# A change to a kernel

A Trainium2 kernel in raw Bass. Each change is traced through the code before it is run; then its result is given, and at the end why.

## The inputs

From the reference program:

~~~python
kernel_name = 'mk_lm_tower_d2_tok_ids768_r4_53eee7'
~~~

The reference program's inputs, by name, type and shape:

~~~text
x: int32 [16, 128]
mask_BS_i1_0: int32 [16, 128]
L0_tok_tok_table: float32 [30522, 192]
L0_tok_seg_table: float32 [2, 192]
L0_tok_pos_table: float32 [128, 192]
L0_tok_gamma: float32 [192]
L0_tok_beta: float32 [192]
L0_attn_w_norm1: float32 [192]
L0_attn_W_in: float32 [384, 192]
L0_attn_W_gate: float32 [384, 192]
L0_attn_W_xproj: float32 [128, 384]
L0_attn_W_dt: float32 [384, 96]
L0_attn_b_dt: float32 [384]
L0_attn_A_log: float32 [384, 16]
L0_attn_D_skip: float32 [384]
L0_attn_W_out: float32 [192, 384]
L0_attn_w_ffn_norm: float32 [192]
L0_attn_W_up: float32 [512, 192]
L0_attn_W_gate_ffn: float32 [512, 192]
L0_attn_W_down: float32 [192, 512]
L0_ffn_W1: float32 [8, 768, 192]
L0_ffn_b1: float32 [8, 768]
L0_ffn_W2: float32 [8, 192, 768]
L0_ffn_b2: float32 [8, 192]
L0_ffn_Wr1: float32 [192, 192]
L0_ffn_br1: float32 [192]
L0_ffn_Wr2: float32 [8, 192]
L0_ffn_br2: float32 [8]
L1_attn_c_attn_w: float32 [192, 576]
L1_attn_c_attn_b: float32 [576]
L1_attn_c_proj_w: float32 [192, 192]
L1_attn_c_proj_b: float32 [192]
L1_ffn_gate_w: float32 [16, 192]
L1_ffn_w1: float32 [16, 512, 192]
L1_ffn_w2: float32 [16, 192, 512]
L1_ffn_w3: float32 [16, 512, 192]
L1_ffn_sw1: float32 [1024, 192]
L1_ffn_sw2: float32 [192, 1024]
L1_ffn_sw3: float32 [1024, 192]
~~~

## The kernel

This version passes the check below. Parts that the changes do not touch are left out, as marked.

~~~python
from contextlib import ExitStack
import concourse.bass as bass
from concourse import mybir
F32 = mybir.dt.float32
I32 = mybir.dt.int32
BF16 = mybir.dt.bfloat16
ACT = mybir.ActivationFunctionType
ALU = mybir.AluOpType
AXX = mybir.AxisListType.X
ds = bass.ds
P = 128
B = 16
D = 192
KH = 96
# ... lines 15 to 21 left out
EF0, EF1 = 6, 4
# ... lines 23 to 30 left out
NB0, NB1 = blocks_needed(E0), blocks_needed(E1)
REG = (B + 1) * P
# ... lines 33 to 40 left out
V_N1, V_NF, V_BR1, V_BDT, V_DSK, V_BQK, V_ALOG, V_END = 0, 2, 4, 6, 9, 12, 18, 18 + DG * NST
def tower(nc, tok, seg, tok_tab, seg_tab, pos_tab, consts, rows, cols, w_in, w_gate, w_x, w_dt, w_out,
          w_up, w_gf, w_down, w_r1, w_r2, w_qk, w_v, w_proj, w_g, w_s1, w_s3, w_s2, e0_in, e0_out, e1_in, e1_out,
          out):
    with ExitStack() as ctx:
        def sb(name, shape, dt=F32):
            return ctx.enter_context(nc.sbuf_tensor(name, shape, dt))
        def sem(name):
            return ctx.enter_context(nc.semaphore(name))
        ps = ctx.enter_context(nc.psum_tensor("ps", [P, 8, 512], F32))
        sorted_rows = [nc.dram_tensor(f"sorted{n}", (ne * REG + P, D), F32, kind="Internal").ap() for n, ne in ((0, E0), (1, E1))]
        expert_rows = [nc.dram_tensor(f"expert{n}", (nb * P, D), F32, kind="Internal").ap() for n, nb in ((0, NB0), (1, NB1))]
        h_rows = sb("h_rows", [P, B, D])
        x_rows = sb("x_rows", [P, B, D])
        tok_i = sb("tok_i", [P, B], I32)
        seg_i = sb("seg_i", [P, B], I32)
        cst = sb("cst", [P, C_END])
        row = sb("row", [P, R_END])
        col = sb("col", [P, V_END])
        pos = sb("pos", [P, D])
        sel = sb("sel", [KH, 32], BF16)
        wreg = sb("wreg", [P, 7936])
        def carve(shapes):
            out, at = [], 0
            for parts, *dims in shapes:
                n = 1
                for d in dims:
                    n *= d
                ap = wreg[0:parts, at:at + n]
                out.append(ap.rearrange("p (a b) -> p a b", a=dims[0]) if len(dims) == 2 else ap)
                at += n
            return out
        win, wgate, wx, wdt, wout, wup, wgf, wdown, wr1, diag_d, neg_a = carve([
            (KH, 2, DG * P), (KH, 2, DG * P), (P, DG, P), (KH, DG * P), (P, DG, D), (KH, 2, FF0 * P),
            (KH, 2, FF0 * P), (P, FF0, D), (KH, 2, D), (P, DG, P), (P, DG, NST)])
        wqk, wv, wproj, ws1, ws3, ws2 = carve([
            (KH, 2, 6 * P), (KH, 2, D), (KH, 2, D), (KH, 2, SF * P), (KH, 2, SF * P), (P, SF, D)])
# ... lines 78 to 84 stand in the diff
        nr = sb("nr", [P, CT, D])
        xT = sb("xT", [KH, 2, CN])
        nrF = sb("nrF", [P, CT, D])
        xTF = sb("xTF", [KH, 2, CN])
        x_rms = sb("x_rms", [P, B])
        st = sb("st", [P, 2 * CT, 6])
        mv = sb("mv", [P, 2 * CT, 2])
        vv, vh, yy, tt = [sb(n, [P, 2 * CT]) for n in ("vv", "vh", "yy", "tt")]
        ti = sb("ti", [P, 2 * CT], I32)
        arena = sb("arena", [P, 13 * 1536 + FF0 * CN])
        def part(n, words, parts=P):
            return arena[0:parts, n:n + words]
        def wide(n):
            return part(n * 1536, 1536).rearrange("p (g t) -> p g t", g=DG)
        zT, dtT, uT, tA = wide(0), wide(1), wide(2), wide(3)
        dec, bxs, hid, hc = [wide(4), wide(5)], wide(6), [wide(7), wide(8)], [wide(9), wide(10)]
        dtN, yT = wide(11), wide(12)
        actT0 = part(13 * 1536, FF0 * CN).rearrange("p (f t) -> p f t", f=FF0)
        bcs = ew_in_all[0][:, :].rearrange("p (k r t) -> p k r t", k=2, r=2)
        dti = xTF[:, 0, :]
        BC = slice(KH, P)
        nrF_flat = nrF[BC, :, :].rearrange("p j d -> p (j d)")
        bc_r = nrF_flat[:, 0:CN]
        bc_b = nrF_flat[:, CN:CN + CN // 2].bitcast(BF16)
        bc_p = sb("bc_p", [KH, CN], BF16)
        bc_n = sb("bc_n", [KH, CN], BF16)
        g1 = part(0, B * D).rearrange("p (t d) -> p t d", t=B)
        g2 = part(B * D, B * D).rearrange("p (t d) -> p t d", t=B)
        ar = er
        qkT = part(6144, 6 * CN).rearrange("p (f t) -> p f t", f=6)
        vr = part(9216, CT * H * (HD + 1)).rearrange("p (t h d) -> p t h d", t=CT, h=H)
        sm = [part(n, H * P).rearrange("p (b a k) -> p b a k", b=4, a=3) for n in (10240, 13824)]
        pT = [part(n, H * P).rearrange("p (h q) -> p h q", h=H) for n in (11776, 15360)]
        xTS = xTF
# ... lines 119 to 124 stand in the diff
        yb = [part(8704 + 256 * k, D) for k in range(2)]
        sc1 = sb("sc1", [P, B, E1])
        sc0 = sc1[:, :, 0:E0]
        hot_all = [sb(f"hot{r}", [P, B * E1]) for r in range(2)]
        row_f = sb("row_f", [P, 2, B])
        row_i = sb("row_i", [P, 2, B], I32)
        seen_all = sb("seen", [P, E1])
        best = sb("best", [P, 2, B])
        gate_w = sb("gate_w", [P, 2, B])
        pos_i = sb("pos_i", [P, 2, B], I32)
        eid = sb("eid", [1, NB1], I32)
        rid = sb("rid", [1, NB1], I32)
        zid = sb("zid", [1, E1], I32)
        zero = sb("zero", [P, D])
        def rt(n, words=256):
            return ew_in_all[1][:, 256 * n:256 * n + words]
        def rb(n, words=256):
            return part(9216 + 256 * n, words)
        def tiles_by(words, t0, nt, ne):
            return words[:, t0 * ne:(t0 + nt) * ne].rearrange("p (t e) -> p t e", e=ne)
        ident = cst[:, C_ID:C_ID + P]
        bproj_b = row[:, R_BP:R_BP + D].rearrange("p (a d) -> p a d", a=1).broadcast_to((P, CT, D))
        s_idx, s_sm, s_wa, s_wb = sem("s_idx"), sem("s_sm"), sem("s_wa"), sem("s_wb")
        s_emb = [sem(f"s_emb{c}") for c in range(3)]
        s_cst, s_neg = sem("s_cst"), sem("s_neg")
        s_fsum, s_fn, s_femb = sem("s_fsum"), sem("s_fn"), sem("s_femb")
        s_hn, s_hnT, s_xT = sem("s_hn"), sem("s_hnT"), sem("s_xT")
        s_z, s_gate, s_sig, s_zs = sem("s_z"), sem("s_gate"), sem("s_sig"), sem("s_zs")
        s_xd, s_dti, s_bcp, s_dt, s_spf, s_sp = [sem(n) for n in ("s_xd", "s_dti", "s_bcp", "s_dt", "s_spf", "s_sp")]
        s_step, s_bch = sem("s_step"), sem("s_bch")
        s_cb, s_bfree, s_cfree = sem("s_cb"), sem("s_bfree"), sem("s_cfree")
        s_decfree, s_cbfree = sem("s_decfree"), sem("s_cbfree")
        s_dec, s_scan, s_cs, s_hc, s_sumd = sem("s_dec"), sem("s_scan"), sem("s_cs"), sem("s_hc"), sem("s_sumd")
        s_y, s_yT, s_op, s_opr = sem("s_y"), sem("s_yT"), sem("s_op"), sem("s_opr")
        s_hf, s_hfT, s_fT = sem("s_hf"), sem("s_hfT"), sem("s_fT")
        s_gu, s_sl, s_act, s_dn = sem("s_gu"), sem("s_sl"), sem("s_act"), sem("s_dn")
        s_xn, s_xnT, s_rT, s_r1, s_hr, s_sc, s_ch = [sem(n) for n in ("s_xn", "s_xnT", "s_rT", "s_r1", "s_hr", "s_sc", "s_ch")]
# ... lines 162 to 172 stand in the diff
        s_ybf = [[sem(f"s_ybf_{m}{k}") for k in range(2)] for m in range(2)]
        s_yo = [[sem(f"s_yo_{m}{k}") for k in range(2)] for m in range(2)]
        s_g = [sem(f"s_g{m}") for m in range(2)]
        t_xn, t_xnT, t_xT, t_qk, t_qkT, t_v, t_vr = [sem(n) for n in ("t_xn", "t_xnT", "t_xT", "t_qk", "t_qkT", "t_v", "t_vr")]
        t_s, t_ms, t_sm, t_p, t_pt, t_pT, t_o, t_or = [sem(n) for n in ("t_s", "t_ms", "t_sm", "t_p", "t_pt", "t_pT", "t_o", "t_or")]
        t_oT, t_oTs, t_pr, t_fn, t_fnT, t_fT = [sem(n) for n in ("t_oT", "t_oTs", "t_pr", "t_fn", "t_fnT", "t_fT")]
        t_rs, t_rsr, t_g, t_u, t_sl, t_act, t_dn, t_ch = [sem(n) for n in ("t_rs", "t_rsr", "t_g", "t_u", "t_sl", "t_act", "t_dn", "t_ch")]
        s_fin, s_out = sem("s_fin"), sem("s_out")
        ctx.enter_context(nc.allow_non_contiguous_dma("small vectors"))
        block = ctx.enter_context(nc.Block())
        leave_at = dict(out=0, rows=2, turn=2, xT=3, mlp=(8, 9, 9, 10), silu=(9, 9, 10, 10), act=(9, 9, 10, 10),
                        down=11, norm=12, turn_again=13, rT=13, router=13, relu=14, scores=14, take_scores=15)
        leave_early = dict(out=0, rows=2, turn=2, xT=3, mlp=(3, 4, 5, 6), silu=(4, 5, 6, 7), act=(4, 5, 6, 7),
                           down=8, norm=10, turn_again=11, rT=11, router=11, relu=12, scores=12, take_scores=13)
        LAST = NCH - 1
        HT, HN = CT // 2, CN // 2
        def half_cols(x):
            return slice(x * HN, (x + 1) * HN)
        mixed_banks = [(2, 3), (4, 5), (6, 7), (0, 0), (0, 0), (0, 0), (0, 0), (0, 1)]
        last_banks = [(0, 1), (2, 3), (4, 5)] * 2 + [(0, 1), (2, 3)]
        qk_order = (4, 5, 0, 1, 2, 3)
        @block.sync
        def _(sp):
            sp.dma_start(tok_i[:, :], tok).then_inc(s_idx, 16)
            sp.dma_start(seg_i[:, :], seg).then_inc(s_idx, 16)
            small = [(pos[:, :], pos_tab), (row[:, :], rows.broadcast_to((P, R_END))), (col[:, :], cols), (cst[:, :], consts)]
            first = [(win, w_in), (wgate, w_gate), (wx, w_x),
                     (wdt, w_dt), (wout, w_out), (wup, w_up), (wgf, w_gf),
                     (wdown, w_down), (wr1, w_r1), (wr2[:, :, :], w_r2), (wg[:, :, :], w_g)]
            later = [(wqk, w_qk), (wv, w_v), (wproj, w_proj),
                     (ws1, w_s1), (ws3, w_s3), (ws2, w_s2)]
            for dst, src in small:
                sp.dma_start(dst, src).then_inc(s_sm, 16)
            for dst, src in first:
                sp.dma_start(dst, src).then_inc(s_wa, 16)
            def expert_loads(m, ne, nb, t_in, t_out, n_in, n_out):
                sp.wait_ge(s_zid[m], 1)
                sp.dma_start(sorted_rows[m][ne * REG:ne * REG + P, :], zero[:, :]).then_inc(s_zero[m], 16)
                with sp.Fori(0, ne // 2) as e:
                    at = [sp.value_load(zid[0:1, ds(e * 2 + k, 1)], min_val=0, max_val=ne * REG - P) for k in range(2)]
                    for r in at:
                        sp.dma_start(sorted_rows[m][ds(r, P), :], zero[:, :]).then_inc(s_zero[m], 16)
# ... lines 215 to 237 stand in the diff
            expert_loads(0, E0, NB0, e0_in, e0_out, 2 * EF0 * P, EF0 * D + EF0 + D)
            expert_loads(1, E1, NB1, e1_in, e1_out, 4 * EF1 * P, EF1 * D)
            for c in range(NCH):
                sp.wait_ge(s_fin, c + 1)
                sp.dma_start(out[c * CT:(c + 1) * CT].rearrange("t p d -> p t d"), h_rows[:, c * CT:(c + 1) * CT, :])\
                  .then_inc(s_out, 16)
            sp.wait_ge(s_out, NCH * 16)
        @block.gpsimd
        def _(pool):
            pool.wait_ge(s_idx, 32)
            def embed(c):
                for t in range(c * CT, (c + 1) * CT):
                    pool.indirect_dma_start(h_rows[:, t, :], None, tok_tab, bass.IndirectOffsetOnAxis(tok_i[:, t:t + 1], 0))\
                        .then_inc(s_emb[min(c, 2)], 16)
                    pool.indirect_dma_start(x_rows[:, t, :], None, seg_tab, bass.IndirectOffsetOnAxis(seg_i[:, t:t + 1], 0))\
                        .then_inc(s_emb[min(c, 2)], 16)
            def spread_row(ap, n):
                return ap.rearrange("p (a d) -> p a d", a=1).broadcast_to((P, n * CT, D))
            def embed_sum(c, n):
                pool.wait_ge(s_emb[c], n * 2 * CT * 16)
                h = h_rows[:, c * CT:(c + n) * CT, :]
                pool.tensor_tensor(h, h, x_rows[:, c * CT:(c + n) * CT, :], ALU.add)
                pool.drain()
                pool.tensor_tensor(h, h, spread_row(pos[:, :], n), ALU.add)
                pool.drain().then_inc(s_fsum, n)
            def embed_affine(c, n):
                pool.wait_ge(s_fn, c + n)
                h = h_rows[:, c * CT:(c + n) * CT, :]
                pool.tensor_tensor(h, h, spread_row(row[:, R_GAM:R_GAM + D], n), ALU.mult)
                pool.drain()
                pool.tensor_tensor(h, h, spread_row(row[:, R_BET:R_BET + D], n), ALU.add)
                pool.drain().then_inc(s_femb, n)
            def scatter(m, n, t0, nt):
                pool.wait_ge(s_row[m], n)
                for t in range(t0, t0 + nt):
                    for r in range(2):
                        pool.indirect_dma_start(sorted_rows[m], bass.IndirectOffsetOnAxis(row_i[:, r, t:t + 1], 0),
# ... lines 275 to 297 left out
            pool.sem_inc(s_cfree, 2)
            scan_chunk(0, True)
            with pool.Fori(1, NCH) as i:
                scan_chunk(i, False)
            def store_blocks(m, nb):
                with pool.Fori(0, nb // 2) as i:
                    for k in range(2):
                        pool.wait_ge(s_yb[m], i * 2 + k + 1)
                        pool.nop(nofuse=True)
                        pool.dma_start(expert_rows[m][ds((i * 2 + k) * P, P), :], yb[k]).then_inc(s_yo[m][k], 16)
                        pool.wait_ge(s_yo[m][k], i * 16 + 16)
                        pool.nop(nofuse=True)
                        pool.drain().then_inc(s_ybf[m][k], 1)
            def gather(m, nb):
                pool.wait_ge(s_gw[m], 1)
                for k in range(2):
                    pool.wait_ge(s_yo[m][k], 16 * (nb // 2))
# ... lines 315 to 320 left out
            for m, nb, parts in ((0, NB0, ((1, 0, 8), (2, 8, 4), (3, 12, 4))), (1, NB1, ((1, 0, 12), (2, 12, 4)))):
                for n, t0, nt in parts:
                    scatter(m, n, t0, nt)
                store_blocks(m, nb)
                gather(m, nb)
        @block.scalar
        def _(act):
# ... lines 328 to 336 left out
            def enter_parts(c):
                for g in range(DG):
                    act.wait_ge(s_dt, c * DG + g + 1)
                    bdt = col[:, V_BDT + g:V_BDT + g + 1]
                    act.activation(tA[:, g, :], ps[:, 5 + g, :], ACT.Abs, bias=bdt)
                    act.activation(dtN[:, g, :], ps[:, 5 + g, :], ACT.Relu, bias=bdt)
# ... lines 343 to 346 left out
            def enter_ln():
                act.activation(tA, tA, ACT.Ln, bias=1.0)
# ... lines 349 to 357 left out
            def leave_router(c):
                act.wait_ge(s_r1, c + 1)
                for k in range(2):
                    act.activation(xT[:, k, :], ps[0:KH, 5 + k, :], ACT.Relu, bias=col[0:KH, V_BR1 + k:V_BR1 + k + 1])
                act.drain().then_inc(s_hr, 1)
            def scan_chunk(i, first, last):
# ... lines 364 to 370 left out
                at = leave_early if last else leave_at
                if first:
                    keep_rows(0)
                for s in range(NST):
# ... lines 375 to 398 left out
                    if not first:
                        leave_silu(i - 1, [f for f in range(FF0) if at["silu"][f] == s])
                        if s == at["relu"]:
                            leave_router(i - 1)
            def take_y(c):
                act.wait_ge(s_y, c + 1)
                act.activation(yT, ps[:, 2:5, :], ACT.Copy).then_inc(s_yT, 1)
            act.sem_inc(s_cbfree, 1)
            enter_gates(0, (0, 1, 2))
            enter_low(0)
            enter_parts(0)
            enter_exp()
            enter_ln()
            take_steps(0)
            scan_chunk(0, True, False)
            with act.Fori(1, NCH - 1) as i:
                scan_chunk(i, False, False)
            scan_chunk(NCH - 1, False, True)
            take_y(NCH - 1)
            def half_silu(x, f):
                act.wait_ge(s_gu, LAST * FF0 + x * FF0 + f + 1)
                act.activation(actT0[:, f, half_cols(x)], ps[:, 4 * x + f % 2, 0:HN], ACT.Silu).then_inc(s_sl, 1)
            def half_router(x):
                act.wait_ge(s_r1, LAST + x + 1)
                for k in range(2):
                    act.activation(xT[:, k, half_cols(x)], ps[0:KH, 4 * x + 2, k * HN:(k + 1) * HN], ACT.Relu,
                                   bias=col[0:KH, V_BR1 + k:V_BR1 + k + 1])
                act.drain().then_inc(s_hr, 1)
            for x in range(2):
                for f in range(FF0):
                    half_silu(x, f)
            half_router(0)
            half_router(1)
            def route_exp(m, ne):
                act.wait_ge(s_dl[m], 1)
                act.activation(rb(3, B), rb(2, B), ACT.Exp)
                if m:
# ... lines 436 to 448 stand in the diff
                act.activation(actT1[:, f, :], ps[:, banks[f][0], :], ACT.Silu).then_inc(t_sl, 1)
            def attention_chunk(i, first):
                if not first:
                    shared_silu(i - 1, 0, mixed_banks)
                    shared_silu(i - 1, 1, mixed_banks)
                for n, f in enumerate(qk_order):
                    act.wait_ge(t_qk, i * 6 + n + 1)
                    act.activation(qkT[:, f, :], ps[:, 2 + f, :], ACT.Identity, bias=col[:, V_BQK + f:V_BQK + f + 1])\
                        .then_inc(t_qkT, 1)
                if not first:
                    shared_silu(i - 1, 2, mixed_banks)
                for t in range(CT):
                    act.wait_ge(t_sm, i * CT + t + 1)
                    act.activation(sm[t % 2], sm[t % 2], ACT.Exp, scale=HD ** -0.5)
                    act.drain().then_inc(t_p, 1)
                    if not first:
                        shared_silu(i - 1, 3 + t, mixed_banks)
                    if t >= 2:
                        act.wait_ge(t_o, i * CT + t - 1)
                    for a, bank in ((0, 6), (1, 7), (2, 6)):
                        act.wait_ge(t_pt, (i * CT + t) * 3 + a + 1)
                        act.activation(pT[t % 2][:, 4 * a:4 * a + 4, :], ps[:, bank, :].rearrange("p (h q) -> p h q", h=4), ACT.Copy)\
                            .then_inc(t_pT, 1)
                if not first:
                    shared_silu(i - 1, 7, mixed_banks)
            attention_chunk(0, True)
            with act.Fori(1, NCH) as i:
                attention_chunk(i, False)
            for f in range(3):
                shared_silu(NCH - 1, f, last_banks)
            route_exp(1, E1)
            for f in range(3, SF):
                shared_silu(NCH - 1, f, last_banks)
            with act.Fori(0, NB1 // 2) as i:
                for k in range(2):
                    act.wait_ge(s_bh[1], i * 2 + k + 1)
                    act.activation(hbT[k][:, 0:EF1, :], ps[:, 1 + 2 * k, :].rearrange("p (f t) -> p f t", f=EF1), ACT.Silu)
                    act.drain().then_inc(s_bg, 1)
        @block.tensor
        def _(pe):
# ... lines 489 to 493 left out
            def accumulate(o, pairs):
                for n, (lhs, rhs) in enumerate(pairs):
                    last = pe.matmul(o, lhs, rhs, start=(n == 0), stop=(n == len(pairs) - 1))
                return last
# ... lines 498 to 511 left out
            def enter_in(c, g, after=None):
# ... lines 513 to 519 left out
                accumulate(ps[:, (5, 7, 6)[g], :], [(wgate[:, k, m], xTF[:, k, :]) for k in range(2)]).then_inc(s_gate, 1)
                if g:
                    pe.wait_ge(s_sig, c * DG + g)
                accumulate(ps[:, (6, 5, 7)[g], :], [(win[:, k, m], xTF[:, k, :]) for k in range(2)]).then_inc(s_z, 1)
            def enter_low(c):
                pe.wait_ge(s_zs, c * DG + DG)
                accumulate(ps[:, 5, :], [(wx[:, g, :], zT[:, g, :]) for g in range(DG)]).then_inc(s_xd, 1)
# ... lines 527 to 531 left out
            def leave_out(c):
                pe.wait_ge(s_yT, c + 1)
                for j in range(CT):
                    last = accumulate(row_slot(5, j), [(yT[:, g, j * P:(j + 1) * P], wout[:, g, :]) for g in range(DG)])
# ... lines 536 to 539 left out
            def leave_mlp(c, f):
# ... lines 541 to 545 left out
                accumulate(ps[:, (5, 7, 6, 5)[f], :], [(wgf[:, k, m], xT[:, k, :]) for k in range(2)])
                if f:
                    pe.wait_ge(s_sl, c * FF0 + f)
                accumulate(ps[:, (6, 5, 7, 6)[f], :], [(wup[:, k, m], xT[:, k, :]) for k in range(2)]).then_inc(s_gu, 1)
            def leave_down(c):
                pe.wait_ge(s_act, c * FF0 + FF0)
                for j in range(CT):
                    o = ps[:, (7, 5)[j // 2], (j % 2) * D:(j % 2 + 1) * D]
                    last = accumulate(o, [(actT0[:, f, j * P:(j + 1) * P], wdown[:, f, :]) for f in range(FF0)])
# ... lines 555 to 558 left out
            def leave_router(c):
                pe.wait_ge(s_rT, c + 1)
                for f in range(2):
                    last = accumulate(ps[0:KH, 5 + f, :], [(wr1[:, k, f * KH:(f + 1) * KH], xT[:, k, :]) for k in range(2)])
                last.then_inc(s_r1, 1)
            def leave_scores(c):
                pe.wait_ge(s_hr, c + 1)
                for j in range(CT):
                    last = accumulate(ps[:, 7, j * E0:(j + 1) * E0], [(xT[:, k, j * P:(j + 1) * P], wr2[:, k, :]) for k in range(2)])
# ... lines 568 to 574 left out
            def scan_chunk(i, first, last):
                at = leave_early if last else leave_at
# ... lines 577 to 580 left out
                for s in range(NST):
# ... lines 582 to 585 left out
                    if not first and s == at["out"]:
# ... lines 587 to 591 left out
                    if not first and s == at["turn"]:
# ... lines 593 to 604 left out
                    if not first:
                        for f in range(FF0):
                            if s == at["mlp"][f]:
# ... lines 608 to 610 left out
                        if s == at["down"]:
                            leave_down(i - 1)
                        if s == at["turn_again"]:
                            leave_turn_again(i - 1)
                        if s == at["router"]:
                            leave_router(i - 1)
                        if s == at["scores"]:
# ... lines 618 to 627 left out
            pe.sem_inc(s_sumd, 2)
# ... lines 629 to 639 left out
            with pe.Fori(1, NCH - 1) as i:
                scan_chunk(i, False, False)
            scan_chunk(NCH - 1, False, True)
            def half_out(x):
                pe.wait_ge(s_yT, NCH)
                for j in range(HT):
                    t = slice((HT * x + j) * P, (HT * x + j + 1) * P)
                    last = accumulate(ps[:, 4 * x, j * D:(j + 1) * D], [(yT[:, g, t], wout[:, g, :]) for g in range(DG)])
# ... lines 648 to 655 left out
            def half_mlp(x, f):
# ... lines 657 to 661 left out
                accumulate(ps[:, 4 * x + f % 2, 0:HN], [(wgf[:, k, m], xT[:, k, half_cols(x)]) for k in range(2)])
                accumulate(ps[:, 4 * x + 2 + f % 2, 0:HN], [(wup[:, k, m], xT[:, k, half_cols(x)]) for k in range(2)])\
                    .then_inc(s_gu, 1)
            def half_down(x):
                pe.wait_ge(s_act, (LAST + x) * FF0 + FF0)
                for j in range(HT):
                    t = slice((HT * x + j) * P, (HT * x + j + 1) * P)
                    last = accumulate(ps[:, 4 * x, j * D:(j + 1) * D], [(actT0[:, f, t], wdown[:, f, :]) for f in range(FF0)])
                last.then_inc(s_dn, 1)
            def half_router(x):
                pe.wait_ge(s_rT, LAST + x + 1)
                for k in range(2):
                    last = accumulate(ps[0:KH, 4 * x + 2, k * HN:(k + 1) * HN],
                                      [(wr1[:, c, k * KH:(k + 1) * KH], xT[:, c, half_cols(x)]) for c in range(2)])
                last.then_inc(s_r1, 1)
            def half_scores(x):
                pe.wait_ge(s_hr, LAST + x + 1)
                for j in range(HT):
                    t = slice((HT * x + j) * P, (HT * x + j + 1) * P)
                    last = accumulate(ps[:, 4 * x + 3, j * E0:(j + 1) * E0], [(xT[:, k, t], wr2[:, k, :]) for k in range(2)])
                last.then_inc(s_sc, 1)
            half_out(0)
            half_out(1)
            half_turn(0, s_hf, s_hfT)
            half_mlp(0, 0)
            half_mlp(0, 1)
            half_turn(1, s_hf, s_hfT)
            half_mlp(0, 2)
            half_mlp(0, 3)
            half_mlp(1, 0)
            half_down(0)
            half_mlp(1, 1)
            half_mlp(1, 2)
            half_mlp(1, 3)
            half_turn(0, s_xn, s_xnT)
            half_down(1)
            half_router(0)
            half_scores(0)
            half_turn(1, s_xn, s_xnT)
            half_router(1)
            half_scores(1)
# ... lines 703 to 741 stand in the diff
            def shared_gate(i, f, banks):
                m = slice(f * P, (f + 1) * P)
                accumulate(ps[:, banks[f][0], :], [(ws1[:, k, m], xTS[:, k, :]) for k in range(2)]).then_inc(t_g, 1)
            def shared_up(i, f, banks):
                m = slice(f * P, (f + 1) * P)
                if banks[f][0] == banks[f][1]:
                    pe.wait_ge(t_sl, i * SF + f + 1)
                accumulate(ps[:, banks[f][1], :], [(ws3[:, k, m], xTS[:, k, :]) for k in range(2)]).then_inc(t_u, 1)
            def shared_down(i, bank):
                pe.wait_ge(t_act, i * SF + SF)
                for j in range(CT):
                    last = accumulate(row_slot(bank, j), [(actT1[:, f, j * P:(j + 1) * P], ws2[:, f, :]) for f in range(SF)])
                last.then_inc(t_dn, 1)
            def attention_chunk(i, first, final):
                if not first:
                    pe.wait_ge(t_fT, i)
                    for f in range(2):
                        shared_gate(i - 1, f, mixed_banks)
                        shared_up(i - 1, f, mixed_banks)
                pe.wait_ge(t_xn, i + 1)
                transposes(ar, 0).then_inc(t_xnT, 1)
                pe.wait_ge(t_xT, i + 1)
                for n, f in enumerate(qk_order):
                    if not first and n == 0:
                        pe.wait_ge(t_rsr, i)
                    if not first and n in (2, 4):
                        pe.wait_ge(t_act, (i - 1) * SF + n // 2)
                    accumulate(ps[:, 2 + f, :], [(wqk[:, k, f * P:(f + 1) * P], xT[:, k, :]) for k in range(2)])\
                        .then_inc(t_qk, 1)
                for j in range(CT):
                    last = accumulate(row_slot(0, j), [(xT[:, k, j * P:(j + 1) * P], wv[:, k, :]) for k in range(2)])
                last.then_inc(t_v, 1)
                if not first:
                    pe.wait_ge(t_qkT, i * 6 + 2)
                    shared_gate(i - 1, 2, mixed_banks)
                    shared_up(i - 1, 2, mixed_banks)
                pe.wait_ge(t_qkT, i * 6 + 6)
# ... lines 779 to 827 left out
                for j in range(CT):
                    last = accumulate(row_slot(4, j), [(xT[:, k, j * P:(j + 1) * P], wproj[:, k, :]) for k in range(2)])
# ... lines 830 to 838 left out
                for j in range(CT):
                    last = accumulate(ps[:, 6, j * E1:(j + 1) * E1], [(xTS[:, k, j * P:(j + 1) * P], wg[:, k, :]) for k in range(2)])
# ... lines 841 to 845 left out
            with pe.Fori(1, NCH - 1) as i:
# ... lines 847 to 865 left out
        def _(ve):
            def rstd(out, n, eps, rms):
# ... lines 868 to 879 left out
                for step in range(3):
# ... lines 881 to 885 left out
                    ve.scalar_tensor_tensor(out=out if step == 2 else y, in0=t, scalar=1.5, in1=y, op0=ALU.add, op1=ALU.mult)
# ... lines 887 to 915 left out
            ve.sem_inc(s_bfree, 2)
            ve.sem_inc(s_decfree, 2)
# ... lines 918 to 929 left out
            def enter_scale(c):
                tiles = ds(c * CT, CT)
# ... lines 932 to 965 left out
            def leave_rows(c):
                ve.wait_ge(s_op, c + 1)
                chunk = ds(c * CT, CT)
# ... lines 969 to 982 left out
            def leave_norm(c):
# ... lines 984 to 990 left out
                ve.tensor_copy(h_rows[:, ds(c * CT, CT), :], er[:, :, :])
                ve.tensor_copy(x_rows[:, ds(c * CT, CT), :], nr[:, :, :])
# ... lines 993 to 996 left out
            def leave_scores(c):
                ve.wait_ge(s_sc, c + 1)
                ve.tensor_tensor(sc0[:, ds(c * CT, CT), :], ps[:, 7, 0:CT * E0].rearrange("p (j e) -> p j e", e=E0),
# ... lines 1000 to 1047 left out
            def route_blocks(m, ne, n, nb, bank):
# ... lines 1049 to 1061 left out
                past, theirs = [arena[0:1, n:n + nb * ne].rearrange("p (b e) -> p b e", e=ne) for n in (15360, 16384)]
                num, done = [arena[0:1, n:n + nb] for n in (17408, 17472)]
                block = cst[0:1, C_BLK:C_BLK + nb]
                ve.tensor_tensor(past, last[0:1, :].rearrange("p (a e) -> p a e", a=1).broadcast_to((1, nb, ne)),
                                 block.rearrange("p (b a) -> p b a", a=1).broadcast_to((1, nb, ne)), ALU.is_le)
                ve.drain()
                ve.tensor_tensor(theirs, past, blocks[0:1, :].rearrange("p (a e) -> p a e", a=1).broadcast_to((1, nb, ne)), ALU.mult)
# ... lines 1069 to 1071 left out
                ve.tensor_scalar(eid[:, 0:nb], num, float(ne - 1), None, ALU.min)
                ve.drain()
                ve.tensor_tensor(done, block, done, ALU.subtract)
                ve.tensor_scalar(num, num, float(REG), None, ALU.mult)
# ... lines 1076 to 1078 left out
                ve.tensor_scalar(rid[:, 0:nb], num, float(ne * REG), None, ALU.min)
# ... lines 1080 to 1111 left out
            def scan_chunk(i, first, last):
                at = leave_early if last else leave_at
                ve.tensor_tensor(uT, dtN, zT, ALU.mult)
                ve.drain()
                for s in range(NST):
# ... lines 1117 to 1125 left out
                    if not first and s == at["rows"]:
# ... lines 1127 to 1141 left out
                    if not first:
                        if s == at["xT"]:
                            leave_xT(i - 1)
                        leave_act(i - 1, [f for f in range(FF0) if at["act"][f] == s])
                        if s == at["norm"]:
                            leave_norm(i - 1)
                        if s == at["rT"]:
                            leave_rT(i - 1)
                        if s == at["take_scores"]:
# ... lines 1151 to 1176 left out
            with ve.Fori(1, NCH - 1) as i:
# ... lines 1178 to 1204 left out
                norm(nr[:, mine, :], er[:, mine, :], LN_EPS, n=HT)
                ve.drain().then_inc(s_xn, 1)
                ve.tensor_copy(h_rows[:, rows, :], er[:, mine, :])
                ve.tensor_copy(x_rows[:, rows, :], nr[:, mine, :])
            def half_rT(x):
                ve.wait_ge(s_xnT, LAST + x + 1)
                ve.tensor_copy(xT[:, :, half_cols(x)], ps[0:KH, 4 * x + 1, :].rearrange("p (k t) -> p k t", k=2))
                ve.drain().then_inc(s_rT, 1)
            def half_scores(x):
                ve.wait_ge(s_sc, LAST + x + 1)
                rows, mine = half_tiles(x)
                ve.tensor_tensor(sc0[:, rows, :], ps[:, 4 * x + 3, 0:HT * E0].rearrange("p (j e) -> p j e", e=E0),
                                 row[:, R_BR2:R_BR2 + E0].rearrange("p (a e) -> p a e", a=1).broadcast_to((P, HT, E0)), ALU.add)
                ve.drain().then_inc(s_ch, 1)
            route_places(0, E0, 2, 2 * CT, CT, 6)
            half_rows(0)
            half_xT(0)
            half_rows(1)
            half_act(0, 0)
            half_act(0, 1)
            half_xT(1)
            half_act(0, 2)
            half_act(0, 3)
            half_act(1, 0)
            half_act(1, 1)
            half_norm(0)
            half_act(1, 2)
            half_act(1, 3)
            half_rT(0)
            half_norm(1)
            half_scores(0)
            half_rT(1)
            half_scores(1)
            route_picks(0, E0, 3 * CT, CT)
            route_places(0, E0, 3, 3 * CT, CT, 6)
            route_blocks(0, E0, 4, NB0, 5)
            route_weights(0, E0)
# ... lines 1242 to 1275 stand in the diff
                    ve.scalar_tensor_tensor(out=dst(j), in0=g1[:, ds(t0 + j, 1), :], scalar=gate_w[:, 0, ds(t0 + j, 1)],
                                            in1=src(j), op0=ALU.mult, op1=ALU.add)
                ve.drain()
                for j in range(CT):
                    ve.scalar_tensor_tensor(out=dst(j), in0=g2[:, ds(t0 + j, 1), :], scalar=gate_w[:, 1, ds(t0 + j, 1)],
                                            in1=dst(j), op0=ALU.mult, op1=ALU.add)
                ve.drain()
            causal = cst[:, C_CAUSAL:C_CAUSAL + P].rearrange("p (a b k) -> p a b k", a=1, b=1).broadcast_to((P, 4, 3, P))
            ve.memset(vr[:, :, :, HD:HD + 1], 1.0)
            def joined(i):
                ve.wait_ge(s_g[0], i * (2 * CT * 16) + 2 * CT * 16)
                hr = lambda j: h_rows[:, ds(i * CT + j, 1), :]
                add_experts(0, hr, hr, i * CT)
                norm(ar, h_rows[:, ds(i * CT, CT), :], LN_EPS)
                ve.drain().then_inc(t_xn, 1)
            def shared_mul(i, f, banks):
                ve.wait_ge(t_u, i * SF + f + 1)
                ve.wait_ge(t_sl, i * SF + f + 1)
                ve.tensor_tensor(actT1[:, f, :], actT1[:, f, :], ps[:, banks[f][1], :], ALU.mult).then_inc(t_act, 1)
            def shared_rows(i, bank):
                ve.wait_ge(t_dn, i + 1)
                h = h_rows[:, ds(i * CT, CT), :].rearrange("p (b j) d -> p b j d", b=2)
                ve.tensor_tensor(h, h, rows_of(bank), ALU.add)
                ve.drain().then_inc(t_ch, 1)
            def attention_chunk(i, first, more):
                chunk = h_rows[:, ds(i * CT, CT), :]
                if not first:
                    shared_mul(i - 1, 0, mixed_banks)
                    shared_mul(i - 1, 1, mixed_banks)
                ve.wait_ge(t_xnT, i + 1)
                ve.tensor_copy(xT[:, :, :], ps[0:KH, 0:2, :])
                ve.drain().then_inc(t_xT, 1)
                ve.tensor_tensor(chunk, chunk, bproj_b, ALU.add)
                if more:
                    joined(i + 1)
                else:
# ... lines 1312 to 1358 left out
                ve.tensor_copy(x_rows[:, ds(i * CT, CT), :], nr[:, :, :])
                if not first:
                    shared_rows(i - 1, 2)
                if not more:
# ... lines 1363 to 1367 left out
                ve.tensor_copy(sc1[:, ds(i * CT, CT), :], ps[:, 6, 0:CT * E1].rearrange("p (j e) -> p j e", e=E1))
# ... lines 1369 to 1372 left out
            with ve.Fori(1, NCH - 1) as i:
# ... lines 1374 to 1385 left out
            with ve.Fori(0, NCH) as i:
                ve.wait_ge(s_g[1], i * (2 * CT * 16) + 2 * CT * 16)
                hr = lambda j: h_rows[:, ds(i * CT + j, 1), :]
                add_experts(1, hr, hr, i * CT)
                ve.drain().then_inc(s_fin, 1)
def kernel(**inputs):
# ... lines 1392 to 1415 left out
    c[:, C_REG:C_REG + E1] = REG * np.arange(E1)
# ... lines 1417 to 1451 left out
~~~

## The check

Each version is built for the chip and then run in the instruction-level simulator with its race detector on. The run must end, and the outputs must be finite and agree with the reference within bounds. A version can fail by a data race, a semaphore race, a deadlock, NaN or inf, wrong values, a read of memory that it has not written, or a refusal by the build. The simulator fills memory that was never written with NaN and refuses most reads of bytes that still belong to an earlier tile. The race detector takes semaphore waits and drains, with what follows from them, as order. Queue order serves between TensorE's matmuls and transposes, except in the row-tile case below; on another engine it does not order a compute instruction's write after an earlier compute instruction's read, whatever the distance. It also counts as data races, when nothing orders them, two engines on one PSUM bank and 32-partition quadrant, reads included; two matmuls from different row tiles of one tiling mode into one bank and quadrant; and two Pool instructions in which different Q7 cores both read or both write the same 16 partitions, the cores being counted from each operand's start partition. A wait on an engine's compute instruction covers its earlier compute instructions. Most reads of SBUF or PSUM bytes last written under another tensor's name are refused, padding included.

## Change 1, to the kernel above

~~~diff
--- before.py
+++ after.py
@@ -78,7 +78,6 @@
         wr2 = sb("wr2", [KH, 2, E0])
         wg = sb("wg", [KH, 2, E1])
         ew_in_all = [sb(f"ew_in{k}", [P, 2048]) for k in range(2)]
-        ew_in = [w[0:KH, :] for w in ew_in_all]
         ew_out = [sb(f"ew_out{k}", [P, EF0 * D + EF0 + D]) for k in range(2)]
         er = sb("er", [P, CT, D])
         mr = sb("mr", [P, CT, D])
@@ -119,6 +118,12 @@
         rden = part(13312, H)
         smax = part(13328, H)
         actT1 = part(17920, SF * CN).rearrange("p (f t) -> p f t", f=SF)
+        EW = 11264
+        e_in = [[w[0:KH, :] for w in ew_in_all] + [part(EW + step * x, n, KH) for x in range(2)]
+                for step, n in ((2886, 1536), (2816, 2048))]
+        e_out = [[w[:, :] for w in ew_out] + [part(EW + step * x + n, step - n) for x in range(2)]
+                 for step, n in ((2886, 1536), (2816, 2048))]
+        QUADS = (0, NB0 // 4)
         xb = [part(6144 + 256 * k, D) for k in range(2)]
         xbT = [part(6656 + 256 * k, 2 * P, KH).rearrange("p (k t) -> p k t", k=2) for k in range(2)]
         hbT = [part(7168 + 768 * k, EF0 * P).rearrange("p (f t) -> p f t", f=EF0) for k in range(2)]
@@ -162,11 +167,11 @@
         s_mask, s_rank, s_row, s_dl, s_ex, s_zid, s_pos, s_gw, s_zero = [[sem(f"{n}{m}") for m in range(2)] for n in
                                                                     ("s_mask", "s_rank", "s_row", "s_dl", "s_ex", "s_zid", "s_pos", "s_gw", "s_zero")]
         s_scat = [sem(f"s_scat{m}") for m in range(2)]
-        s_w1 = [[sem(f"s_w1_{m}{k}") for k in range(2)] for m in range(2)]
-        s_w2 = [[sem(f"s_w2_{m}{k}") for k in range(2)] for m in range(2)]
+        s_w1 = [sem(f"s_w1_{k}") for k in range(4)]
+        s_w2 = [sem(f"s_w2_{k}") for k in range(4)]
         s_xb = [[sem(f"s_xb_{m}{k}") for k in range(2)] for m in range(2)]
-        s_w1f = [[sem(f"s_w1f_{m}{k}") for k in range(2)] for m in range(2)]
-        s_w2f = [[sem(f"s_w2f_{m}{k}") for k in range(2)] for m in range(2)]
+        s_w1f = [sem(f"s_w1f_{k}") for k in range(4)]
+        s_w2f = [sem(f"s_w2f_{k}") for k in range(4)]
         s_xbf = [[sem(f"s_xbf_{m}{k}") for k in range(2)] for m in range(2)]
         s_bt, s_bx, s_bh, s_ba, s_by, s_yb = [[sem(f"{n}{m}") for m in range(2)] for n in ("s_bt", "s_bx", "s_bh", "s_ba", "s_by", "s_yb")]
         s_bg = sem("s_bg")
@@ -215,23 +220,22 @@
                 sp.wait_ge(s_pos[m], 1)
                 sp.wait_ge(s_scat[m], 2 * B * 16)
                 sp.wait_ge(s_zero[m], (ne + 1) * 16)
-                with sp.Fori(0, nb // 2) as i:
-                    for k in range(2):
-                        sp.wait_ge(s_xbf[m][k], i + 1)
+                with sp.Fori(0, nb // 4) as i:
+                    for j in range(4):
+                        k = j % 2
+                        sp.wait_ge(s_xbf[m][k], i * 2 + j // 2 + 1)
                         sp.nop(nofuse=True)
-                        r = sp.value_load(rid[0:1, ds(i * 2 + k, 1)], min_val=0, max_val=ne * REG)
+                        r = sp.value_load(rid[0:1, ds(i * 4 + j, 1)], min_val=0, max_val=ne * REG)
                         sp.dma_start(xb[k], sorted_rows[m][ds(r, P), :]).then_inc(s_xb[m][k], 16)
-                    e = [sp.value_load(eid[0:1, ds(i * 2 + k, 1)], min_val=0, max_val=ne - 1) for k in range(2)]
-                    for k in range(2):
-                        sp.wait_ge(s_w1f[m][k], i + 1)
+                        e = sp.value_load(eid[0:1, ds(i * 4 + j, 1)], min_val=0, max_val=ne - 1)
+                        sp.wait_ge(s_w1f[j], i + QUADS[m] + 1)
                         sp.nop(nofuse=True)
-                        sp.dma_start(ew_in[k][:, 0:n_in], t_in[ds(e[k], 1), :, :].rearrange("a p n -> (a p) n"))\
-                          .then_inc(s_w1[m][k], 16)
-                    for k in range(2):
-                        sp.wait_ge(s_w2f[m][k], i + 1)
+                        sp.dma_start(e_in[m][j][:, 0:n_in], t_in[ds(e, 1), :, :].rearrange("a p n -> (a p) n"))\
+                          .then_inc(s_w1[j], 16)
+                        sp.wait_ge(s_w2f[j], i + QUADS[m] + 1)
                         sp.nop(nofuse=True)
-                        sp.dma_start(ew_out[k][:, 0:n_out], t_out[ds(e[k], 1), :, :].rearrange("a p n -> (a p) n"))\
-                          .then_inc(s_w2[m][k], 16)
+                        sp.dma_start(e_out[m][j][:, 0:n_out], t_out[ds(e, 1), :, :].rearrange("a p n -> (a p) n"))\
+                          .then_inc(s_w2[j], 16)
             sp.wait_ge(s_ch, NCH + 1)
             for dst, src in later:
                 sp.dma_start(dst, src).then_inc(s_wb, 16)
@@ -436,13 +440,14 @@
                     act.activation(rb(5, B * ne), rb(4, B * ne), ACT.Exp)
                 act.drain().then_inc(s_ex[m], 1)
             route_exp(0, E0)
-            with act.Fori(0, NB0 // 2) as i:
-                for k in range(2):
-                    act.wait_ge(s_w2[0][k], i * 16 + 16)
-                    act.wait_ge(s_bh[0], i * 2 + k + 1)
+            with act.Fori(0, NB0 // 4) as i:
+                for j in range(4):
+                    k, w = j % 2, e_out[0][j]
+                    act.wait_ge(s_w2[j], i * 16 + 16)
+                    act.wait_ge(s_bh[0], i * 4 + j + 1)
                     for f in range(EF0):
                         act.activation(hbT[k][:, f, :], ps[:, 1 + 2 * k + f // 4, (f % 4) * P:(f % 4 + 1) * P], ACT.Relu,
-                                       bias=ew_out[k][:, EF0 * D + f:EF0 * D + f + 1])
+                                       bias=w[:, EF0 * D + f:EF0 * D + f + 1])
                     act.drain().then_inc(s_ba[0], 1)
             def shared_silu(i, f, banks):
                 act.wait_ge(t_g, i * SF + f + 1)
@@ -703,39 +708,48 @@
             def expert_blocks(m, nb, fg, gated):
                 for k in range(2):
                     pe.sem_inc(s_xbf[m][k], 1)
-                    pe.sem_inc(s_w1f[m][k], 1)
-                    pe.sem_inc(s_w2f[m][k], 1)
+                if m == 0:
+                    for j in range(4):
+                        pe.sem_inc(s_w1f[j], 1)
+                        pe.sem_inc(s_w2f[j], 1)
                 n_in = fg * P
-                def turn(i):
+                at = QUADS[m] * 16
+                def turn(i, h):
                     for k in range(2):
-                        pe.wait_ge(s_xb[m][k], i * 16 + 16)
+                        pe.wait_ge(s_xb[m][k], i * 32 + h * 16 + 16)
                         for c in range(2):
                             last = pe.transpose(ps[0:KH, 7 * k, c * P:(c + 1) * P], xb[k][:, c * KH:(c + 1) * KH], ident)
                         last.then_inc(s_bt[m], 1)
-                def pair(i, more):
+                def pair(i, h, more):
                     for k in range(2):
-                        pe.wait_ge(s_bx[m], i * 2 + k + 1)
-                        pe.wait_ge(s_w1[m][k], i * 16 + 16)
+                        j = 2 * h + k
+                        pe.wait_ge(s_bx[m], i * 4 + j + 1)
+                        pe.wait_ge(s_w1[j], i * 16 + at + 16)
                         for half in range(2 if gated else 1):
                             for f in range(fg):
                                 bank = 1 + 2 * k + (half if gated else f // 4)
                                 base = 2 * n_in * half
                                 last = accumulate(ps[:, bank, (f % 4) * P:(f % 4 + 1) * P],
-                                                  [(ew_in[k][:, base + c * n_in + f * P:base + c * n_in + (f + 1) * P], xbT[k][:, c, :])
+                                                  [(e_in[m][j][:, base + c * n_in + f * P:base + c * n_in + (f + 1) * P], xbT[k][:, c, :])
                                                    for c in range(2)])
                         last.then_inc(s_bh[m], 1)
-                        pe.drain().then_inc(s_w1f[m][k], 1)
-                    if more:
-                        turn(i + 1)
+                        pe.drain().then_inc(s_w1f[j], 1)
+                    if h == 0:
+                        turn(i, 1)
+                    elif more:
+                        turn(i + 1, 0)
                     for k in range(2):
-                        pe.wait_ge(s_ba[m], i * 2 + k + 1)
-                        pe.wait_ge(s_w2[m][k], i * 16 + 16)
-                        accumulate(ps[:, 5 + k, 0:D], [(hbT[k][:, f, :], ew_out[k][:, f * D:(f + 1) * D]) for f in range(fg)])\
+                        j = 2 * h + k
+                        pe.wait_ge(s_ba[m], i * 4 + j + 1)
+                        pe.wait_ge(s_w2[j], i * 16 + at + 16)
+                        accumulate(ps[:, 5 + k, 0:D], [(hbT[k][:, f, :], e_out[m][j][:, f * D:(f + 1) * D]) for f in range(fg)])\
                             .then_inc(s_by[m], 1)
-                turn(0)
-                with pe.Fori(0, nb // 2 - 1) as i:
-                    pair(i, True)
-                pair(nb // 2 - 1, False)
+                turn(0, 0)
+                with pe.Fori(0, nb // 4 - 1) as i:
+                    pair(i, 0, True)
+                    pair(i, 1, True)
+                pair(nb // 4 - 1, 0, True)
+                pair(nb // 4 - 1, 1, False)
             route_ranks(0, E0, 3, CT, 6)
             route_totals(0, E0, 5)
             expert_blocks(0, NB0, EF0, False)
@@ -1242,34 +1256,39 @@
             def expert_rows_out(m, nb, gated):
                 for k in range(2):
                     ve.sem_inc(s_ybf[m][k], 1)
-                def turn(i):
+                def turn(i, h):
                     for k in range(2):
-                        ve.wait_ge(s_bt[m], i * 2 + k + 1)
+                        ve.wait_ge(s_bt[m], i * 4 + 2 * h + k + 1)
                         ve.tensor_copy(xbT[k], ps[0:KH, 7 * k, 0:2 * P].rearrange("p (c t) -> p c t", c=2))\
                             .then_inc(s_bx[m], 1)
                         ve.drain().then_inc(s_xbf[m][k], 1)
-                def pair(i, more):
+                def pair(i, h, more):
                     if gated:
                         for k in range(2):
-                            ve.wait_ge(s_bg, i * 2 + k + 1)
+                            ve.wait_ge(s_bg, i * 4 + 2 * h + k + 1)
                             ve.tensor_tensor(hbT[k][:, 0:EF1, :], hbT[k][:, 0:EF1, :],
                                              ps[:, 2 + 2 * k, :].rearrange("p (f t) -> p f t", f=EF1), ALU.mult)
                             ve.drain().then_inc(s_ba[m], 1)
-                    if more:
-                        turn(i + 1)
+                    if h == 0:
+                        turn(i, 1)
+                    elif more:
+                        turn(i + 1, 0)
                     for k in range(2):
-                        ve.wait_ge(s_by[m], i * 2 + k + 1)
-                        ve.wait_ge(s_ybf[m][k], i + 1)
+                        j = 2 * h + k
+                        ve.wait_ge(s_by[m], i * 4 + j + 1)
+                        ve.wait_ge(s_ybf[m][k], i * 2 + h + 1)
                         if gated:
                             last = ve.tensor_copy(yb[k], ps[:, 5 + k, 0:D])
                         else:
-                            last = ve.tensor_tensor(yb[k], ps[:, 5 + k, 0:D], ew_out[k][:, EF0 * D + EF0:], ALU.add)
+                            last = ve.tensor_tensor(yb[k], ps[:, 5 + k, 0:D], e_out[0][j][:, EF0 * D + EF0:EF0 * D + EF0 + D], ALU.add)
                         last.then_inc(s_yb[m], 1)
-                        ve.drain().then_inc(s_w2f[m][k], 1)
-                turn(0)
-                with ve.Fori(0, nb // 2 - 1) as i:
-                    pair(i, True)
-                pair(nb // 2 - 1, False)
+                        ve.drain().then_inc(s_w2f[j], 1)
+                turn(0, 0)
+                with ve.Fori(0, nb // 4 - 1) as i:
+                    pair(i, 0, True)
+                    pair(i, 1, True)
+                pair(nb // 4 - 1, 0, True)
+                pair(nb // 4 - 1, 1, False)
             expert_rows_out(0, NB0, False)
             def add_experts(m, dst, src, t0):
                 for j in range(CT):
~~~

### Trace

1. The diff, hunk by hunk.
 - `ew_in` goes.
 - `e_in`, `e_out` give four weight slots: two in `ew_in_all`/`ew_out`, two in `arena` from 11264. `QUADS = (0, NB0 // 4)`.
 - `s_w1`, `s_w2`, `s_w1f`, `s_w2f` become four semaphores each, shared by both layers.
 - SP: four blocks per trip. Each does the `xb[k]` load, then the weight-in load, then the weight-out load.
 - ACT: the first layer's ReLU loop has four blocks per trip.
 - PE: `turn(i, h)`, `pair(i, h, more)`; banks 0/7, 1 to 4, and 5+k.
 - VE: the same split; `yb[k]` from bank 5+k; frees `s_w2f[j]`.

2. Arena bytes. `EF0*D + EF0 + D` = 1152+6+192 = 1350. For m=0 the slots are in 11264..12800, out ..14150, in ..15686, out ..17036. For m=1: in 11264..13312, out ..14080, in ..16128, out ..16896. `actT1` starts at 17920, and `num`, `done` at 17408, 17472. Within one layer no slot overlaps another.

3. Do older users of those words still run? `hc` and `dtN` belong to the scan. `past` and `theirs` at 15360 and 16384 are read before `eid` is written, and SP loads only after `sp.wait_ge(s_pos[m], 1)`, whose increment is in a left-out line. `sm` and `pT` of the last attention chunk feed the scores that routing of m=1 consumes. The `rb` slots shown being used, 2 to 5, end at 10752 in route 1's width of at most 256. Larger `rb` indices would be in left-out lines. No conflict appears in the printed ones.

4. Counts across layers. `s_w1f[j]` gets 1 from PE plus one per quad, so `QUADS[1] + 1` after m=0. SP's m=1 trip 0 waits for `i + QUADS[m] + 1`, the same number. `s_w1[j]` stands at 16·(NB0//4) then, and PE waits `i * 16 + at + 16`. These agree. Whether NB0 and NB1 divide by 4 rests on `blocks_needed`, which is left out.

5. Can SP stall for ever? Trip 0: j=0,1 need `s_xbf` ≥ 1 (PE's start value); j=2 needs ≥ 2, given by VE `turn(0,0)`. PE's `pair(0,0)` uses slots 0 and 1, already loaded, then `turn(0,1)` uses xb loads j=2,3. Trip 1, j=0 needs `s_xbf[0]` ≥ 3 (`turn(0,1)`), `s_w1f[0]` ≥ 2 and `s_w2f[0]` ≥ 2 (both from pair (0,0)). None needs a later load. A middle trip repeats with i added; the last has no further turn. No cycle.

6. Buffer reuse around `xbT` and `hbT`. VE overwrites `xbT[k]` after `s_bt`, which PE posts after the earlier matmuls. ACT overwrites `hbT[k]` after `s_bh`, posted after the earlier down products on PE's queue. Banks 1 to 4 are rewritten after `s_ba`. Banks 0 and 7 are rewritten after an xb load that waited for `s_xbf`. All closed.

7. Banks 5 and 6: what holds PE's next down product until VE has read the last one? PE does only `pe.wait_ge(s_ba[m], i * 4 + j + 1)` and `pe.wait_ge(s_w2[j], i * 16 + at + 16)`. VE's read is `ve.tensor_tensor(yb[k], ps[:, 5 + k, 0:D], ...)`, followed by `ve.drain().then_inc(s_w2f[j], 1)`. In the removed code slot k served every pair, so `s_w2[k]` for the next pair implied that SP had passed `s_w2f[k]`, hence that VE had read bank 5+k. Now pair (0,1) uses slots 2 and 3, whose first loads need only PE's own starting increment. That chain has gone.

8. Does another chain replace it for m=0? Take PE's `pair(0, 1)`, k=1, writing bank 6, against VE's read of bank 6 in `pair(0, 0)`, k=1.
 - `s_bx` ≥ 4 comes from VE `turn(0,1)`, which precedes that read on VE.
 - `s_ba[0]` ≥ 4 comes from ACT, which waits only for `s_w2` and `s_bh`, both free of VE's read.
 - `s_w2[3]` ≥ 16 is the first load of slot 3, gated by `s_w2f[3]` ≥ 1, the initial increment.
 - `turn(1, 0)` waits for `s_xb[0][0]` and `s_xb[0][1]` ≥ 48. SP's trip 1 loads xb[1] after passing j=0's `s_w2f[0]` ≥ 2, so VE's k=0 read is covered. It loads xb[1] before it waits for `s_w2f[1]` ≥ 2, so the k=1 read is not.
 So bank 5 is ordered here by chance of SP's sequence, and bank 6 is not ordered by anything.

9. Other trips. For `pair(1, 0)`, `turn(1,1)` waits for the xb load j=3 of trip 1, which follows `s_w2f[2]` ≥ 2 but precedes `s_w2f[3]` ≥ 2: again bank 6 open. In the last `pair(nb // 4 - 1, 1, False)` no turn runs, so neither bank 5 nor bank 6 has cover. Could Pool's `s_ybf` help? Only VE waits for it. A VE read held there leaves even more time for PE to arrive.

10. m=1. `s_ba[1]` comes from VE's multiply in `pair(i, h)`, after the previous pair's reads on VE, and its `drain` precedes the increment. So banks 5 and 6 are ordered in the gated layer. The hole is in the first layer only.

11. Is the pair a conflict? PE writes and VE reads bank 6, all four quadrants, same columns. The Trainium skill's page on PSUM says that two engines on one bank and quadrant at once raise a collision error and that the hardware does not arbitrate, so nothing in the chip supplies the missing order.

12. Weighing. Arena layout, counts and progress close, except the left-out definition of block numbers and some routing scratch. The missing order on bank 6 stands in every trip of the first layer, and a detector that takes only waits and drains as order should report it. Wrong values from an overwritten partial would come after. The forecast is a data race between PE's down product and VE's `yb` read.

Verdict before the run: it fails with a data race (chance of passing: 6 in 100).

### Result

The version failed with a data race.

~~~text
PsumBankConflict: PSUM bank conflict (core 0): PE WRITE(ps) and the earlier DVE READ(ps) both use PSUM bank 6, partitions 0-31, and nothing orders them: the earlier instruction is DVE instruction #853 and engine PE is only synchronized with DVE instructions through #852.
Prior Instruction I-6364 : DVE TensorTensor wait:S[s_ybf_01]>=R[DVE_tmp_6355] out=[dt.float32@arena_set+8960:[[22016, 128], [1, 192]]] in=[dt.float32@ps_set+3072:[[4096, 128], [1, 192]], dt.float32@ew_out1_set+1158:[[1350, 128], [1, 192]]] op=AluOpType.add  update:S[s_yb0]++1
Current Instruction I-3404 :  PE Matmult wait:S[s_w2_3]>=R[PE_tmp_3289] out=[dt.float32@ps_set+3072:[[4096, 128], [1, 192]]] in=[dt.float32@arena_set+15686:[[22016, 128], [1, 192]], dt.float32@arena_set+7936:[[22016, 128], [1, 128]]] start_tensor_calc=True stop_tensor_calc=False tile_size=(128, 128) tile_position=(0, 0) 
~~~

## Trying a fix

Steps 7 and 8 found this: PE's matmul reading slot 3 at arena 15686, released by `s_w2_3`, overwrites bank 6 while DVE #853 reads it. PE needs the read two blocks back; the previous pair's `s_w2f` supplies it, starting increment included.

~~~diff
--- before.py
+++ after.py
@@ -743,4 +743,5 @@
                         pe.wait_ge(s_ba[m], i * 4 + j + 1)
                         pe.wait_ge(s_w2[j], i * 16 + at + 16)
+                        pe.wait_ge(s_w2f[(j + 2) % 4], i + QUADS[m] + 1 + h)
                         accumulate(ps[:, 5 + k, 0:D], [(hbT[k][:, f, :], e_out[m][j][:, f * D:(f + 1) * D]) for f in range(fg)])\
                             .then_inc(s_by[m], 1)
~~~

For `h == 1` the count is reached by slot k's release in the same trip, for `h == 0` by slot 2+k's in the trip before; trip 0 passes on the starting increment. Both releases follow the VE drain after the bank read. VE reaches that read from products PE has already issued, so no cycle appears. The remaining risk is left-out routing scratch above `arena` word 11264, which is likely harmless. Chance of passing: 87 in 100.

The patched version passed the check.

The pass confirms the order for banks 5 and 6 in the simulator; the patched version was not run on a chip. It cures the fault and keeps the four slots. PE gives up any overlap of a product with VE's read two blocks back; in the gated layer step 10's order already covered this. "trip 0 passes on the starting increment" holds for `m == 0`; for `m == 1`, QUADS[1] releases count too. Calling left-out scratch harmless was a guess.

## Why change 1 failed

The rule comes from the check's text and the Trainium skill's page on PSUM: two engines may not use one bank and quadrant unless something orders them. Before the change each slot's reload passed `s_w2f[k]`, which VE posts after reading bank 5+k, so PE's wait on `s_w2` carried the bank order too.

A chip is exposed too: the page says that colliding reads mostly return wrong data, and an early product would replace unread rows.

The trace in hindsight. Step 7 decided it, by seeing that the bank order had ridden on the slot reload. Step 8 then separated bank 5, covered in `pair(0, 1)`, from bank 6, which is open.

Steps 3 and 4 rest partly on left-out lines: who posts `s_pos`, other routing scratch, and `blocks_needed`. The patched version keeps the four slots and their counts, so its pass settles those doubts for the simulator. Step 9's further openings (`pair(1, 0)` on bank 6, and both banks in the last pair) follow from the code, but the message shows one pair of accesses.

To carry over. When a buffer is given more slots, list every order that the old reload wait carried besides the buffer's own reuse, such as the release of a PSUM output bank that still alternates between two. Check that some chain of waits still carries each order that the program needs, and add a wait where none does.
